# A change to a kernel

A Trainium2 kernel in Tile. Each change is traced through the code before it is run; then its result is given, and at the end why.

## The inputs

The reference program's inputs, by name, type and shape:

~~~text
x: float32 [8, 2048, 64]
adj: float32 [2048, 2048]
L0_gnn_H: float32 [2048, 64]
L0_gnn_W: float32 [64, 64]
L0_gnn_W_ind: float32 [64, 64]
L0_gnn_a_node: float32 [64]
L0_gnn_a_gn: float32 [64]
L0_gnn_a_ge: float32 [64]
L0_gnn_fcW: float32 [64, 128]
L0_gnn_fcb: float32 [128]
L0_gnn_av: float32 [128]
L1_gnn_W: float32 [64, 64]
L2_gnn_node_embeddings: float32 [2048, 16]
L2_gnn_weights_pool: float32 [16, 4, 64, 64]
L2_gnn_bias_pool: float32 [16, 64]
L3_gnn_intervention_value: float32 [1, 64]
L3_gnn_W1: float32 [64, 128]
L3_gnn_b1: float32 [64]
L3_gnn_W2: float32 [64, 64]
L3_gnn_b2: float32 [64]
~~~

## The kernel

This version passes the check below. Parts that the changes do not touch are left out, as marked.

~~~python
from contextlib import ExitStack
import concourse.bass as bass
import concourse.tile as tile
from concourse import mybir
from concourse.masks import make_identity, make_upper_triangular
from concourse._compat import with_exitstack
F32 = mybir.dt.float32
F32R = mybir.dt.float32r
BF16 = mybir.dt.bfloat16
I32 = mybir.dt.int32
U32 = mybir.dt.uint32
U8 = mybir.dt.uint8
# ... lines 13 to 15 left out
PSUM = bass.MemoryType.PSUM
# ... lines 17 to 49 left out
):
    nc = tc.nc
    B, N, F = out.shape
    E = h_nt.shape[2]
    D = emb.shape[1]
    P = 128
    NT = N // P
    NP = B // 2
    C = 512
    NCH = N // C
    JT = C // P
    BF = B * F
    assert 2 * F == P and 2 * E == P and B == 8 and N % C == 0 and BF == C
    const = ctx.enter_context(tc.tile_pool(name="const", bufs=1))
    dram = ctx.enter_context(tc.tile_pool(name="dram", bufs=1, space=DRAM))
    adj_pool = ctx.enter_context(tc.tile_pool(name="adj", bufs=1, side="right"))
# ... lines 66 to 113 left out
    def split(pool, src, tag, bufs, shape, eng=nc.vector, pin=False):
# ... lines 115 to 118 left out
        kept(eng.tensor_tensor(lo, src, hi.bitcast(F32) if eng is nc.gpsimd else hi, ALU.subtract))
        return hi, lo
    def mm(*args, **kw):
        tc.keep_in_program_order(nc.tensor.matmul(*args, **kw))
    def transpose(dst, src):
        tc.keep_in_program_order(nc.tensor.transpose(dst, src, ident))
    ident = const.tile([P, P], F32, name="ident")
    make_identity(nc, ident)
    ident_r = const.tile([P, P], F32R, name="ident_r")
    nc.vector.tensor_copy(ident_r, ident)
    ones = const.tile([P, P], F32, name="ones")
    nc.vector.memset(ones, 1.0)
    neg_half = const.tile([P, 32], F32, name="neg_half")
    nc.vector.memset(neg_half, -0.5)
    dinv = const.tile([P, NT], F32, name="dinv")
    fcav = const.tile([P, 2, 2, P], F32, name="fcav")
    flat = fcav.rearrange("p i b f -> p (i b f)")
    fc2, bd_ind, av2 = flat[:, 0:P], flat[:, P:2 * P], flat[:, 2 * P:2 * P + F]
    fcb_col, av_col = flat[:, 2 * P + F:2 * P + F + 1], flat[:, 2 * P + F + 1:2 * P + F + 2]
    age = flat[:, 2 * P + F + 2:2 * P + 2 * F + 2]
    MIX = 2 * P + 2 * F + 2
    wrong = const.tile([P, 7], F32, name="wrong")
    nc.vector.memset(wrong, 0.0)
    va_scope = ExitStack()
    va = va_scope.enter_context(tc.tile_pool(name="va", bufs=1))
    hy_scope = ExitStack()
    hy = hy_scope.enter_context(tc.tile_pool(name="hy", bufs=1))
    tab2 = hy.tile([P, C], F32R, name="tab2")
    ts2 = hy.tile([P, 16], F32R, name="ts2")
    order = hy.tile([P, NT], U32, name="order")
    def staged(name):
        return va.tile([P, JT, P], F32, tag="x", name=name, bufs=2)
    def load_adj(t, g):
        tc.keep_in_program_order(nc.gpsimd.dma_start(adj[t][g], adj_t[t * P:(t + 1) * P, cols(g, N // 2)]))
    def adj_c(t, c):
        return adj[t][c // 2][:, cols(c % 2)]
    def onto_diagonal(t, eng, op):
        block = adj_c(t, t // JT)[:, cols(t % JT, P)]
        eng.tensor_tensor(block, block.bitcast(F32), ident, op)
    ones_r = hy.tile([P, P], F32R, name="ones_r")
    nc.vector.tensor_copy(ones_r, ones)
    number = hy.tile([P, 12], F32, name="number")
    for i in range(12):
        nc.gpsimd.memset(number[:, i:i + 1], -1.0 - i)
    deg4 = hy.tile([P, C], F32, name="deg4")
    HROW = BF + 8 + E
    hs_hbm = dram.tile([N, HROW], F32, name="hs_hbm")
    x1_hbm = [dram.tile([P, NT, P], F32, name=f"x1_hbm{p}") for p in range(NP)]
    x2_hbm = [dram.tile([P, NT, P], F32, name=f"x2_hbm{p}") for p in range(NP - 1)]
    inv_hbm = dram.tile([P, N], F32, name="inv_hbm")
    gs_hbm = dram.tile([N, BF], F32, name="gs_hbm")
    u0_hbm = [dram.tile([P, N], F32, name=f"u0_hbm{p}") for p in range(NP)]
    terms = [dram.tile([NP * P, N], F32, name=f"{name}_hbm") for name in ("xt", "u1", "u2", "u3")]
    xt_hbm, u1_hbm, u2_hbm, u3_hbm = ([a[p * P:(p + 1) * P, :] for p in range(NP)] for a in terms)
    est_hbm = dram.tile([P, N], F32, name="est_hbm")
    adj_hbm = dram.tile([8, P, N], F32, name="adj_hbm")
    wst_hbm = dram.tile([P, F // 2, P], F32, name="wst_hbm")
    y_hbm = dram.tile([N // 256, F, B, 4, F], F32, name="y_hbm")
    xb_hbm = dram.tile([NP, P, NT, P], F32, name="xb_hbm")
    x3_hbm = dram.tile([NP, P, NT, P], F32, name="x3_hbm")
    bias_hbm = dram.tile([P, NT, F], F32, name="bias_hbm")
    XT, XB = 1, NP
    def adj_tile(pool, t):
        return [pool.tile([P, N // 2], F32R, name=f"adj{t}_{g}") for g in range(2)]
    LEND, LENT = 7, 8
    def column_halves(a):
        return [a[:, cols(g, N // 2)] for g in range(2)]
    def lent_tiles():
        tiles = []
        for i in range(2):
            more = adj_pool.tile([P, LENT // 2, N], F32R, tag=f"more{i}", name="adj_more")
            tiles += [column_halves(more[:, k, :]) for k in range(LENT // 2)]
        return tiles
    adj = [adj_tile(adj_pool, t) for t in range(LEND)] + lent_tiles()
    hrows = {}
    def fetch_rows(t):
        if t < NT and t not in hrows:
            hrows[t] = hy.tile([P, HROW], F32, tag="hrow", name="hrow", bufs=4)
            tc.keep_in_program_order(nc.gpsimd.indirect_dma_start(
                out=hrows[t], out_offset=None, in_=hs_hbm[:],
# ... lines 199 to 206 stand in the diff
            nc.scalar.copy(slot[i * E:(i + 1) * E, :], pt)
        one_hot[t] = []
        for s in range(sum(n > t for n in SLOT_TILES)):
            o = hrp.tile([P, P], F32R, tag="o", name="o", bufs=17)
            if t == 0:
                tc.keep_in_program_order(
                    nc.vector.tensor_scalar(o, slot, float(s + 1), None, op0=ALU.is_equal)
                )
            else:
                far = hy.tile([P, P], BF16, tag="far", name="far", bufs=2)
                nc.scalar.activation(far, slot, AF.Abs, bias=number[:, s:s + 1])
                nc.scalar.activation(o, far, AF.Relu, bias=1.0, scale=-1.0)
            one_hot[t].append(o)
    def load_x(dst, p, c, eng=nc.sync):
        load = eng.dma_start(dst, x_n[p, c])
        if eng is nc.gpsimd:
            tc.keep_in_program_order(load)
    pending = []
    def later(n, f):
        pending.append([n, f])
    soon = []
    def after(n, f, *more):
        soon.append([n, lambda: (f(), after(*more) if more else None)])
    def tick():
        for e in pending + soon:
            e[0] -= 1
        while pending and pending[0][0] <= 0:
            pending.pop(0)[1]()
        for e in [e for e in soon if e[0] <= 0]:
            soon.remove(e)
            e[1]()
    places = {}
    xc, part = {}, {}
    mixed, free = set(), set()
    def fetch(p, c, eng=nc.sync):
        xc[p, c] = staged("xc")
        load_x(xc[p, c], p, c, eng)
    def parts(p, c):
        part[c] = split(va, xc.pop((p, c)), f"v{c}", 1, [P, JT, P], nc.gpsimd, p == 0)
    def products():
        deg1 = hy.tile([P, NT], F32, name="deg1")
        def degrees(g):
            du = pph.tile([P, 2, C], F32, tag="ph", name=f"du{g}", bufs=2)
            for t in range(NT):
                for i in range(2):
                    mm(
                        du[:, i, :], lhsT=ones_r, rhs=adj_c(t, 2 * g + i), start=t == 0, stop=t == NT - 1
                    )
                    yield
            for i in range(2):
                c = 2 * g + i
                r = slice(c * P // NCH, (c + 1) * P // NCH)
                evacuate(deg4[r, :], du[r, i, :])
        def inverses():
            pdc = places["small"]([P, JT, P], "pdc")
            for j in range(JT):
                transpose(pdc[:, j, :], deg4[:, cols(j, P)])
            pdc = pdc.rearrange("p j (c r) -> p c j r", c=NCH)[:, :, :, 0]
            d1 = deg1.rearrange("p (c j) -> p c j", c=NCH)
            nc.vector.tensor_scalar(d1, pdc, 1.0, None, op0=ALU.add)
            nc.gpsimd.tensor_tensor(dinv, deg1, neg_half[:, :NT], ALU.pow)
            nc.vector.tensor_scalar(d1, pdc, 1.0, None, op0=ALU.max)
            nc.vector.reciprocal(deg1, deg1)
            for _ in range(20):
                yield
            for c in range(NCH):
                pt = places["small"]([P, C], "pinv")
                for j in range(JT):
                    k = c * JT + j
                    transpose(pt[:, cols(j, P)], deg1[:, k:k + 1].to_broadcast([P, P]))
# ... lines 277 to 283 stand in the diff
                own = (2 * g, 2 * g + 1)
                ug = pph.tile([P, 2, C], F32, tag="ph", name="ug", bufs=2)
                u = {c: ug[:, c % 2, :] for c in own}
                turning = inverses() if p == 0 and g == 1 else iter(())
                for t in range(NT):
                    for i in range(2):
                        for c in own:
                            mm(
                                u[c], lhsT=part[t // JT][i][:, t % JT, :], rhs=adj_c(t, c),
                                start=t == 0 and i == 0, stop=t == NT - 1 and i == 1,
                            )
                            tick()
                            if t > 1:
                                next(turning, None)
                            yield
                    if p == NP - 1 and g == 1 and t % JT == JT - 1:
                        first_parts(t // JT, free)
                    if p + 1 < NP and t % JT == JT - 1:
                        c = t // JT
                        if g == 1:
                            parts(p + 1, c)
                        if g == 1 and c < 2 or g == 0 and c >= 2:
                            fetch(p + 1, (c + 2) % NCH)
                if p == NP - 1:
                    for t in range(g * NT // 2, (g + 1) * NT // 2):
                        onto_diagonal(t, nc.gpsimd, ALU.add)
                for c in own:
                    ut = va.tile([P, C], F32, tag="ut", name="ut", bufs=2)
                    nc.scalar.copy(ut, u[c])
                    nc.sync.dma_start(u0_hbm[p][:, cols(c)], ut)
                if p == 0 and g == 0:
                    yield from degrees(0)
                    yield from degrees(1)
    def fill(n):
        for _ in range(n):
            if next(filler, None) == "wait":
                tick()
    def first_parts(c, where):
        where.add(c)
        if c in mixed and c in free:
            l1_parts(0, c)
    ph_scope = ExitStack()
    pph = ph_scope.enter_context(tc.tile_pool(name="ph", bufs=1, space=PSUM))
    with tc.tile_pool(name="pa_ps", bufs=1, space=PSUM) as pps:
        pa_scope = ExitStack()
        pa = pa_scope.enter_context(tc.tile_pool(name="pa", bufs=1))
        xs_scope = ExitStack()
        xs = xs_scope.enter_context(tc.tile_pool(name="xs", bufs=1, side="right"))
        seen_x = pa.tile([P, 1], F32, name="seen_x")
        firsts = pa.tile([P, 2 * P + 6], F32, name="firsts")
        w0t, a2 = firsts[0:F, 0:P], firsts[0:F, P:P + 2]
        bd66 = firsts[:, P + 2:].rearrange("p (b f) -> p b f", b=2)
        nc.scalar.dma_start(firsts, first)
        m_n = pa.tile([P, NT, E], F32, name="m_n")
        nc.sync.dma_start(m_n, h_nt)
        m_en = pa.tile([P, 2 * HROW], F32, tag="st", name="m_en", bufs=3)[:, 0:2 * C]
        nc.scalar.dma_start(m_en, h_e2)
        xt = {}
        def fetch_xt(t):
            if t < NT:
                if t % (2 * XB) < XB:
                    xt[t] = xs.tile([P, NP, P], F32, tag="xt", name="xt", bufs=XB)
                else:
                    xt[t] = va.tile([P, NP, P], F32, tag=("v2h", "v2l", "v3h", "v3l")[t % XB], name="xt", bufs=1)
                nc.sync.dma_start(xt[t], x_t[t])
        for t in range(2 * XB):
            fetch_xt(t)
        so_scope = ExitStack()
        so = so_scope.enter_context(tc.tile_pool(name="so", bufs=1))
        tri = so.tile([P, P], BF16, name="tri")
        make_upper_triangular(nc, tri, 1.0, diag=False)
        ones_b = so.tile([P, P], BF16, name="ones_b")
        nc.vector.memset(ones_b, 1.0)
        iota = so.tile([P, P], BF16, name="iota")
        nc.gpsimd.iota(iota, [[1, P]], base=0, channel_multiplier=0, allow_small_or_imprecise_dtypes=True)
        row = so.tile([P, 1], F32, name="row")
        nc.gpsimd.iota(row, [[1, 1]], base=0, channel_multiplier=1, allow_small_or_imprecise_dtypes=True)
        caps = so.tile([P, BINS], F32, name="caps")
        for s in range(BINS):
            nc.gpsimd.memset(caps[:, s:s + 1], float(P * SLOT_TILES[s]) if s < len(SLOT_TILES) else 0.0)
# ... lines 364 to 375 left out
        pw = pps.tile([P, 2], F32, tag="sm", name="pw", bufs=2)
# ... lines 377 to 394 left out
        pr = pps.tile(bins, F32, tag="sm", name="pr", bufs=2)
# ... lines 396 to 407 left out
        pc = pps.tile([P, BINS], F32, tag="sm", name="pc", bufs=2)
# ... lines 409 to 417 left out
        pcm = pcm.rearrange("p k (t e) -> p (k t) e", e=E)
        mt = so.tile([P, 2 * C], BF16, name="mt")
        nc.vector.tensor_scalar(mt, m_en, 0.0, None, op0=ALU.is_gt)
        for t in range(NT // 2):
            for k in range(2):
                r = slice(k * E, (k + 1) * E)
# ... lines 424 to 426 left out
        slot = pa.tile([P, NT, E], BF16, name="slot")
        nc.vector.tensor_tensor(slot, pcm, m_n, ALU.mult)
        def place():
# ... lines 430 to 450 left out
            po = pps.tile([P, 2, NT], F32, tag="sm", name="po", bufs=2)
# ... lines 452 to 464 left out
        seen = pa.tile([P, NT, B, 2], F32, name="seen")
        pagg = pps.tile([P, C], F32, tag="agg", name="pagg", bufs=1)
        G = B // 2
        for t in range(NT):
# ... lines 469 to 487 left out
            lr = pa.tile([P, B], F32, tag="lr", name="lr", bufs=2)
# ... lines 489 to 506 left out
            for k in range(2):
                nc.tensor.matmul(
                    pagg[k * E:(k + 1) * E, 0:G * (F + 1)], lhsT=m_n[:, t, :], rhs=ex[:, k].rearrange("p g c -> p (g c)"),
                    start=t == 0, stop=t == NT - 1,
                )
            if t in paced:
                behind(seen[:, t, 0, 0:1])
                load_adj(paced[t], 0)
            if t in (9, 11):
                parts(0, (t - 9) // 2)
        nc.vector.tensor_reduce(
            wrong[:, 2:3], seen.rearrange("p t b c -> p (t b c)"), AX.X, ALU.max, apply_absolute_value=True
        )
        xs_scope.close()
        adj_end = ctx.enter_context(tc.tile_pool(name="adj_end", bufs=1, side="right"))
        adj += [adj_tile(adj_end, t) for t in range(NT - XT, NT)]
        fetch_rows(0)
        fetch_rows(1)
        for c in (2, 3):
            fetch(0, c)
            parts(0, c)
        for t in range(len(paced) + 5, NT):
            load_adj(t, 0)
        to_load = [(t, 1) for t in range(NT)]
        pa_scope.close()
        hrp_scope = ExitStack()
        hrp = hrp_scope.enter_context(tc.tile_pool(name="hrp", bufs=1))
        ta_scope = ExitStack()
        ta = ta_scope.enter_context(tc.tile_pool(name="ta", bufs=1, side="right"))
        places["small"] = lambda shape, name: pps.tile(shape, F32, tag="sm", name=name, bufs=2)
        filler = products()
        fill(8)
        gv = pagg[:, 0:G * (F + 1)].rearrange("p (g c) -> p g c", c=F + 1)
        den = ta.tile([P, G], F32, name="den")
        nc.vector.tensor_scalar(den, gv[:, :, F], 1.0e-30, None, op0=ALU.max)
        nc.vector.reciprocal(den, den)
        agg = ta.tile([P, G, F], F32, name="agg")
        nc.vector.tensor_tensor(agg, gv[:, :, 0:F], den[:, :, None].to_broadcast([P, G, F]), ALU.mult)
        he = ta.tile([P, G, F], F32, name="he")
        nc.scalar.activation(he, agg, AF.Exp)
        nc.vector.tensor_scalar(he, he, -1.0, None, op0=ALU.add)
        nc.vector.scalar_tensor_tensor(he, agg, 0.0, he, op0=ALU.max, op1=ALU.min)
        pht = pps.tile([P, 2, P], F32, tag="sm", name="pht", bufs=2)
        for q in range(2):
            transpose(pht[:, q, :], he[:, 2 * q:2 * q + 2, :].rearrange("p b f -> p (b f)"))
        fill(4)
        het = ta.tile([P, 2, P], F32, name="het")
        nc.scalar.copy(het, pht)
        tf = ta.tile([P, 2, 2, P], F32, name="tf")
        for b in range(2):
            s = slice(b * F, (b + 1) * F)
            pf = pps.tile([P, 2, P], F32, tag="sm", name="pf", bufs=2)
            mm(pf, lhsT=fc2[s, :], rhs=het[s], start=True, stop=True)
            nc.scalar.activation(tf[:, b], pf, AF.Tanh, bias=fcb_col)
        fill(4)
        tab = ta.tile([P, G, F], F32, name="tab")
        tsm = ta.tile([P, 2, G], F32, name="tsm")
        sc = ta.tile([P, 2, G], F32, name="sc")
        nc.vector.tensor_tensor(tab, agg, age[:, None, :].to_broadcast([P, G, F]), ALU.mult)
        nc.vector.tensor_reduce(sc[:, 0, :], tab, AX.X, ALU.add)
        nc.vector.tensor_scalar(sc[:, 0, :], sc[:, 0, :], CLIP, -CLIP, op0=ALU.min, op1=ALU.max)
        nc.scalar.activation(tsm[:, 0, :], sc[:, 0, :], AF.Exp, scale=-1.0)
        nc.vector.scalar_tensor_tensor(
            tab, agg, 1.0, tsm[:, 0, :, None].to_broadcast([P, G, F]), op0=ALU.add, op1=ALU.mult
        )
        lower, upper = slice(0, E), slice(E, P)
        def stack(dst, src, name, pin):
            kept = tc.keep_in_program_order if pin else lambda i: i
            rounded = ta.tile(list(src.shape), F32R, name=name)
            kept(nc.scalar.copy(dst[lower, 0], src[lower]))
            kept(nc.scalar.copy(rounded[upper], src[upper]))
            kept(nc.scalar.copy(dst[lower, 1], src[upper]))
            kept(nc.vector.tensor_tensor(dst[upper, 0], src[lower], dst[lower, 0], ALU.subtract))
            kept(nc.vector.tensor_tensor(dst[upper, 1], src[upper], rounded[upper], ALU.subtract))
        stack(tab2.rearrange("p (k n) -> p k n", k=2), tab.rearrange("p g f -> p (g f)"), "tabr", False)
        pse = pps.tile([P, 2, 2], F32, tag="sm", name="pse", bufs=2)
        for q in range(2):
            for b in range(2):
                mm(pse[:, q, b:b + 1], lhsT=tf[:, b, q, :], rhs=av_col, start=True, stop=True)
        nc.vector.tensor_scalar(
            sc[:, 1, :], pse.rearrange("p q b -> p (q b)"), CLIP, -CLIP, op0=ALU.min, op1=ALU.max
        )
        nc.scalar.activation(tsm[:, 1, :], sc[:, 1, :], AF.Exp)
        nc.vector.tensor_reduce(
            wrong[:, 3:4], sc.rearrange("p i b -> p (i b)"), AX.X, ALU.max, apply_absolute_value=True
# ... lines 592 to 598 stand in the diff
    mp0 = mix_scope.enter_context(tc.tile_pool(name="mix0", bufs=1, side="right"))
    with ExitStack() as pb_scope:
        pps = pb_scope.enter_context(tc.tile_pool(name="pb_ps", bufs=1, space=PSUM))
        places["small"] = lambda shape, name: pps.tile(shape, F32, tag="mm", name=name, bufs=3)
        pl = pb_scope.enter_context(tc.tile_pool(name="pl", bufs=1))
        def begin(t):
            k = tiles.index(t)
            for ahead in tiles[k + 2:k + 4]:
                fetch_rows(ahead)
            hrow = hrows.pop(t)
# ... lines 609 to 615 stand in the diff
            nc.vector.tensor_tensor(
                R[:, 0:S], ps[:, 0:S, 0, :], hrow[:, None, BF:BF + 8].to_broadcast([P, S, B]), ALU.add
            )
            nc.vector.tensor_reduce(R[:, S], ps[:, 0:S, 1, :].rearrange("p s b -> p b s"), AX.X, ALU.add)
            nc.vector.reciprocal(R[:, 0:S + 1], R[:, 0:S + 1])
            co = pl.tile([P, 12, B], F32, tag="co", name="co", bufs=2)
# ... lines 622 to 633 stand in the diff
                for i, (l, r) in enumerate(((ident_r, both[0]), (ident_r, both[1]), (ohs[s], tab2))):
                    mm(pz, lhsT=l, rhs=r, start=i == 0, stop=i == 2)
                if s == 0 and k + 1 < NT:
                    fill(3)
                    now = begin(tiles[k + 1])
                fill(5)
                for _ in range(2):
# ... lines 641 to 657 stand in the diff
                in_=acc.rearrange("p b f -> p (b f)"), in_offset=None,
            )
    hrp_scope.close()
    hy_scope.close()
    lp_scope = ExitStack()
    lp = lp_scope.enter_context(tc.tile_pool(name="l1", bufs=1))
    mp = mix_scope.enter_context(tc.tile_pool(name="mix", bufs=1, side="right"))
    lps_scope = ExitStack()
    lps = lps_scope.enter_context(tc.tile_pool(name="l1_ps", bufs=1, space=PSUM))
    bd_w1 = on_diagonal(lp.tile([P, P], F32, name="bd_w1"), w1_t)
    w1_m = lp.tile([P, 1], F32, name="w1_m")
    centre(bd_w1, w1_m)
    bp = lp.tile([D, F], F32, name="bp")
    nc.sync.dma_start(bp, b_pool)
    nc.vector.tensor_reduce(w1_m[0:D], bp, AX.X, ALU.add)
    nc.vector.scalar_tensor_tensor(bp, w1_m[0:D].to_broadcast([D, F]), -1.0 / F, bp, op0=ALU.mult, op1=ALU.add)
    def wide(c):
        return slice(c * JT, (c + 1) * JT)
    uts, invs, gts, gns, inds, tts, rs = {}, {}, {}, {}, {}, {}, {}
    xn, done, stored, due = [], [0] * NP, set(), set()
    pin = tc.keep_in_program_order
    def normalized(pool, r, dst, centred, then):
        groups = 2 * JT
        r, dst = grouped(r), grouped(dst)
        wide_r = [P, groups, F]
        var, vare, rstd, mean = (
            pool.tile([P, groups], F32, tag=f"ln_{n}", name=f"ln_{n}", bufs=2) for n in "verm"
        )
        xc = pool.tile(wide_r, F32, tag="ln_c", name="ln_c", bufs=1)
        squares, src = (xc, r) if centred else (r, xc)
        def square():
            if not centred:
                pin(nc.vector.tensor_reduce(mean, r, AX.X, ALU.add))
                pin(nc.vector.scalar_tensor_tensor(
                    xc, mean[:, :, None].to_broadcast(wide_r), -1.0 / F, r, op0=ALU.mult, op1=ALU.add
                ))
            pin(nc.scalar.activation(squares, src, AF.Square))
        def power():
            pin(nc.vector.tensor_reduce(var, squares, AX.X, ALU.add))
            pin(nc.vector.tensor_scalar(vare, var, 1.0 / F, EPS, op0=ALU.mult, op1=ALU.add))
            pin(nc.gpsimd.tensor_tensor(rstd, vare, neg_half[:, :groups], ALU.pow))
        def scale():
            pin(nc.vector.tensor_tensor(dst, src, rstd[:, :, None].to_broadcast(wide_r), ALU.mult))
            then()
        return square, 5, power, 9, scale
    steps = NP * NCH
    def mix_load(i):
        if i < steps:
            p, c = divmod(i, NCH)
            uts[i] = mp0.tile([P, C], F32, tag="ut0", name="ut0", bufs=2)
            nc.sync.dma_start(uts[i], u0_hbm[p][:, cols(c)])
            invs[i] = mp0.tile([P, C], F32, tag="inv0", name="inv0", bufs=2)
            nc.sync.dma_start(invs[i], inv_hbm[:, cols(c)])
    def mix_ind(i):
        pi = lps.tile([P, C], F32, tag="mm", name="pi", bufs=4)
        mm(pi, lhsT=bd_ind, rhs=uts.pop(i), start=True, stop=True)
        inds[i] = mp.tile([P, C], F32, tag="ind", name="ind", bufs=3)
        inv = invs.pop(i)
        after(3, lambda: pin(nc.vector.tensor_tensor(inds[i], pi, inv, ALU.mult)))
    def mix_g(i):
        p, c = divmod(i, NCH)
        gn = mp.tile([P, JT, P], F32, tag="gn", name="gn", bufs=2)
        nc.sync.dma_start(
            gn, gs_hbm.rearrange("(p t) f -> p t f", t=NT)[:, wide(c), p * P:(p + 1) * P]
        )
        gns[i] = gn
        pg = lps.tile([P, C], F32, tag="mm", name="pg", bufs=4)
        for j in range(JT):
            transpose(pg[:, cols(j, P)], gn[:, j, :])
        gts[i] = mp.tile([P, C], F32, tag="gt", name="gt", bufs=2)
        pin(nc.scalar.activation(gts[i], pg, AF.Identity, bias=-1.0))
    def mix_x(i):
        if i < steps:
            rs[i] = mp.tile([P, JT, P], F32, tag="r", name="r", bufs=2)
            load_x(rs[i], *divmod(i, NCH))
    def mix_scores(i):
        t1 = []
        for src in (inds[i], gts[i]):
            for b in range(2):
                s = slice(b * F, (b + 1) * F)
                pf = lps.tile([P, C], F32, tag="mm", name="pf", bufs=4)
# ... lines 739 to 750 left out
        pd = lps.tile([P, C], F32, tag="mm", name="pd", bufs=4)
# ... lines 752 to 761 left out
        pt = lps.tile([P, C], F32, tag="mm", name="pt", bufs=4)
# ... lines 763 to 793 left out
        po = lps.tile([P, JT, P], F32, tag="mm", name="po", bufs=4)
# ... lines 795 to 871 left out
    xnp = ctx.enter_context(tc.tile_pool(name="xnp", bufs=1, side="right"))
# ... lines 873 to 876 left out
    ap_ = ap_scope.enter_context(tc.tile_pool(name="apt", bufs=1))
# ... lines 878 to 894 left out
        pb = lps.tile([P, JT, F], F32, tag="mm", name="pb", bufs=4)
# ... lines 896 to 914 left out
    for _ in filler:
# ... lines 916 to 920 left out
    def apt_tile(c, t):
        s = lps.tile([P, C], F32, tag="mm", name="s", bufs=4)
        mm(s, lhsT=el[:, cols(t, P)], rhs=er[c], start=True, stop=True)
        pt = va.tile([P, C], F32, tag=("v0h", "v0l", "v1h", "v1l")[t % 4], name="pt", bufs=1)
        nc.scalar.activation(pt, s, AF.Exp)
        nc.vector.tensor_scalar(pt, pt, 1.0, None, op0=ALU.max)
        if t == 0:
            accs[c] = lp.tile([P, C], F32, tag="r", name="acc", bufs=2) if c else va.tile([P, C], F32, tag="v2h", name="acc", bufs=1)
# ... lines 929 to 933 left out
        sums = lps.tile([P, C], F32, tag="mm", name="sums", bufs=4)
        mm(sums, lhsT=ones, rhs=accs.pop(c), start=True, stop=True)
# ... lines 936 to 943 left out
    for i, (c, t) in enumerate(order_ct):
        ahead += [apt_tile(*ct) for ct in order_ct[i + 2:i + 3]]
        pt = ahead.pop(0)
        if t == 0:
            ug = [pph.tile([P, 2, C], F32, tag="ph", name="ua", bufs=2) for _ in range(2)]
# ... lines 949 to 980 left out
        pn = lps.tile([P, JT, P], F32, tag="mm", name="pn", bufs=4)
# ... lines 982 to 985 left out
        pt = lps.tile([P, C], F32, tag="mm", name="pt", bufs=4)
# ... lines 987 to 1081 left out
    def centred_raw(k):
# ... lines 1083 to 1089 left out
        def both():
# ... lines 1091 to 1099 left out
        return (
            [lambda i=i: add_up(i) for i in range(4)] + [both] + [lambda r=r: subtract(r) for r in parts_w]
# ... lines 1102 to 1151 left out
    def load_unit(u):
        c, k = divmod(u, 2)
        t = xnp.tile([P, B, Q], F32, tag=f"xn{(3, 0, 1)[u % 3]}", name="xg")
# ... lines 1155 to 1165 left out
        return lps.tile([P, C], F32, tag="mm", name=name, bufs=4)
    def first_h(p, c, h, kept=lambda i: i):
        pt = bank("pt")
# ... lines 1169 to 1187 left out
    for _ in filler:
# ... lines 1189 to 1199 left out
    def form(g, s):
# ... lines 1201 to 1204 left out
        else:
            banks = [wps.tile([P, 2, Q], F32, tag="one", name="pw", bufs=2) for _ in range(2)]
# ... lines 1207 to 1222 left out
    py = {}
    def multiply(g, v):
# ... lines 1225 to 1227 left out
        both = py[v - v % 2]
        for i in range(4):
            for j in range(4):
                n = O4 * j + 4 * v + i
                mm(
                    both[32 * j:32 * (j + 1), v % 2, i], lhsT=xg[2 * c + k][:, n], rhs=w_four[k][:, n],
                    start=k == 0 and i == 0, stop=k == 1 and i == 3,
                )
        if v % 2 and k:
            dst = sums_2[:, c % 2, 4 * v - 4:4 * v + 4, hf * H:(hf + 1) * H]
            src = both.rearrange("p a i m o -> p (a i) m o")
            for m in range(4):
                picks.append(lambda m=m: pick(dst, src[:, :, m, :], m, m == 0))
    def chunk_end(c):
# ... lines 1242 to 1264 left out
        def power(h):
            var, rstd = (l2.tile([P, B], F32, tag=f"ln_{n}", name=f"ln_{n}", bufs=2) for n in "vr")
            pin(nc.vector.tensor_reduce(var, grouped(xs[h]), AX.X, ALU.add))
            pin(nc.vector.tensor_scalar(var, var, 1.0 / F, EPS, op0=ALU.mult, op1=ALU.add))
            pin(nc.gpsimd.tensor_tensor(rstd, var, neg_half[:, :B], ALU.pow))
            stds.append(rstd)
        def scale():
            for h in range(2):
                r, y = stds[h][:, :, None].to_broadcast([P, B, F]), grouped(ys[h])
# ... lines 1274 to 1326 left out
    def return_adj(tiles, eng):
        for t in tiles:
# ... lines 1329 to 1353 left out
        pm = lps.tile([P, 3, P], F32, tag="mm", name="pm", bufs=4)
# ... lines 1355 to 1358 left out
        pm1 = lps.tile([P, 1], F32, tag="mm", name="pm1", bufs=4)
        mm(pm1, lhsT=bd_v, rhs=b2c, start=True, stop=True)
# ... lines 1361 to 1366 left out
        po = lps.tile([P, JT, P], F32, tag="mm", name="po", bufs=4)
# ... lines 1368 to 1408 left out
                pl = lps.tile([1, 1], F32, tag="mm", name="pl", bufs=4)
# ... lines 1410 to 1417 left out
    def opening():
        uo = [pph.tile([P, 2, C], F32, tag="ph", name="u", bufs=2) for _ in range(2)]
# ... lines 1420 to 1423 left out
        def passes(tiles):
            for g in range(2):
                for t in tiles:
# ... lines 1427 to 1437 left out
        for n, _ in enumerate(work):
# ... lines 1439 to 1448 left out
        for n, _ in enumerate(passes([*range(LEND, 12)])):
# ... lines 1450 to 1455 left out
        for n, _ in enumerate(passes([*range(12, NT)])):
# ... lines 1457 to 1549 left out
):
    nc = tc.nc
    B, N, F = x.shape
    E = h_en.shape[0]
    D = emb.shape[1]
    P = 128
    NT = N // P
    NP = B // 2
    C = 512
    NCH = N // C
    JT = C // P
    assert 2 * F == P and 2 * E == P and fc_w.shape[1] == P and B % 2 == 0 and N % C == 0
# ... lines 1562 to 1566 left out
    for b in range(B):
# ... lines 1568 to 1606 left out
    def to_rows(psum, tag, bufs, tiles):
        t = psum.tile([P, C], F32, tag=tag, name=tag, bufs=bufs)
        for j, a in enumerate(tiles):
# ... lines 1610 to 1630 left out
    with ExitStack() as l0:
# ... lines 1632 to 1645 left out
        with ExitStack() as hy:
            keep = hy.enter_context(tc.tile_pool(name="keep", bufs=1))
            h_t, gn_b, c_t, half_ge, neg_ha, one_a = ([] for _ in range(6))
            with tc.tile_pool(name="pre", bufs=1) as pre, tc.tile_pool(
                name="pre_ps", bufs=2, space=PSUM
            ) as pps:
# ... lines 1652 to 1657 left out
                m_ne = pre.tile([P, NT, E], U8, name="m_ne")
                hraw = pre.tile([P, N], F32, tag="lg", name="hraw")
                for b in range(2):
                    nc.scalar.dma_start(hraw[b * E:(b + 1) * E, :], h_en)
                nc.vector.tensor_scalar(m_en, hraw, 0.0, None, op0=ALU.is_gt)
                hraw_n = pre.tile([P, NT, E], F32, tag="cn", name="hraw_n")
                nc.scalar.dma_start(hraw_n, h_ne.rearrange("(t p) e -> p t e", p=P))
                nc.vector.tensor_scalar(m_ne, hraw_n, 0.0, None, op0=ALU.is_gt)
                for p in range(NP):
# ... lines 1667 to 1676 left out
                    for c in range(NCH):
                        tiles = range(c * JT, (c + 1) * JT)
                        pt = to_rows(pps, "tr", 2, [xn[:, p, t, :] for t in tiles])
                        evacuate(x_t[:, cols(c)], pt)
                        ph = pps.tile([P, C], F32, tag="mm", name="ph", bufs=4)
                        nc.tensor.matmul(ph, lhsT=bd_w, rhs=x_t[:, cols(c)], start=True, stop=True)
                        evacuate(ht[:, cols(c)], ph)
                        pn = pps.tile([P, C], F32, tag="mm", name="pn", bufs=4)
                        for j, t in enumerate(tiles):
# ... lines 1686 to 1690 left out
                        pg = pps.tile([P, C], F32, tag="mm", name="pg", bufs=4)
                        nc.tensor.matmul(pg, lhsT=bd_gn, rhs=ht[:, cols(c)], start=True, stop=True)
                        evacuate(gb[:, cols(c)], pg)
                        psc = pps.tile([P, C], F32, tag="mm", name="psc", bufs=4)
# ... lines 1695 to 1706 left out
                    for c in range(NCH):
                        tiles = range(c * JT, (c + 1) * JT)
                        pt = to_rows(pps, "tr", 2, [lg[:, cols(t, P)] for t in tiles])
                        evacuate(al_n[:, c * JT:(c + 1) * JT, :], pt.rearrange("p (t f) -> p t f", f=P))
                    pa = pps.tile([P, P], F32, tag="sm", name="pa")
# ... lines 1712 to 1717 left out
                    pat = pps.tile([P, P], F32, tag="sm", name="pat")
                    nc.tensor.transpose(pat, ag, ident)
                    agg_t = pre.tile([P, E], F32, tag="aggt", name="agg_t")
# ... lines 1721 to 1723 left out
                    hg = keep.tile([P, E], F32, name=f"half_ge{p}")
                    na = keep.tile([P, E], F32, name=f"neg_ha{p}")
                    oa = keep.tile([P, E], F32, name=f"one_a{p}")
# ... lines 1727 to 1729 left out
                    pge = pps.tile([P, E], F32, tag="sm", name="pge")
# ... lines 1731 to 1734 left out
                    he = pre.tile([P, E], F32, tag="he", name="he")
# ... lines 1736 to 1739 left out
                    pf = pps.tile([P, 2, E], F32, tag="sm", name="pf")
                    for b in range(2):
                        nc.tensor.matmul(pf[:, b, :], lhsT=fcz[:, b, :], rhs=he, start=True, stop=True)
                    tf = pre.tile([P, 2, E], F32, tag="tf", name="tf")
                    nc.scalar.activation(tf, pf, AF.Tanh, bias=fcb_col)
                    pse = pps.tile([P, 2, E], F32, tag="sm", name="pse")
# ... lines 1746 to 1749 left out
                    se = pre.tile([P, 2, E], F32, tag="se", name="se")
                    nc.vector.tensor_copy(se, pse)
                    cn = pre.tile([P, NT, 2, E], F32, tag="cn", name=f"cn{p}")
                    nc.gpsimd.memset(cn, NEG)
                    for b in range(2):
                        nc.vector.copy_predicated(
                            cn[:, :, b, :], m_ne, se[:, b:b + 1, :].to_broadcast([P, NT, E])
# ... lines 1757 to 1760 left out
                    wide = [P, NT * 2, E]
# ... lines 1762 to 1767 left out
                    for c in range(NCH):
                        tiles = range(c * JT, (c + 1) * JT)
                        pt = to_rows(
                            pps, "tr", 2, [cn[:, t].rearrange("p b e -> p (b e)") for t in tiles]
                        )
                        evacuate(ct[:, cols(c)], pt)
            W = 2 * C
            with tc.tile_pool(name="edge", bufs=1) as ep, tc.tile_pool(
                name="edge_ps", bufs=2, space=PSUM
            ) as eps:
                pick = ep.tile([P, E, 2, F], F32, name="pick")
                for b in range(2):
                    nc.vector.tensor_copy(
                        pick[:, :, b, :],
                        ident[:, b * E:(b + 1) * E][:, :, None].to_broadcast([P, E, F]),
                    )
                for p in range(NP):
                    for hf in range(N // W):
                        acc = eps.tile([P, W], F32, tag="acc", name=f"acc{p}_{hf}")
                        for e in range(E):
                            cb = eps.tile([P, W], F32, tag="cb", name="cb")
                            for k in range(2):
                                nc.tensor.matmul(
                                    cb[:, cols(k)], lhsT=pick[:, e].rearrange("p b f -> p (b f)"),
# ... lines 1792 to 1808 left out
                            nc.vector.tensor_tensor(v, v, cb, ALU.mult)
                            for k in range(2):
                                nc.tensor.matmul(
                                    acc[:, cols(k)], lhsT=ident, rhs=v[:, cols(k)],
                                    start=e == 0, stop=e == E - 1,
                                )
                        g = ep.tile([P, W], F32, tag="d", name="g", bufs=2)
                        nc.vector.tensor_scalar(g, acc, -1.0, None, op0=ALU.add)
                        nc.sync.dma_start(g_hbm[p][:, cols(hf, W)], g)
        adj_pool = ctx.enter_context(tc.tile_pool(name="adj", bufs=1, side="right"))
# ... lines 1819 to 1824 left out
        def product(psum, lhs, plus_identity=False):
            u = [psum.tile([P, C], F32, tag=f"u{c}", name=f"u{c}", bufs=1) for c in range(NCH)]
# ... lines 1827 to 1840 left out
        with tc.tile_pool(name="deg_b", bufs=1) as dbp:
            inv_deg = dbp.tile([P, N], F32, name="inv_deg")
            with tc.tile_pool(name="deg", bufs=1) as dp, tc.tile_pool(
# ... lines 1844 to 1863 left out
            with tc.tile_pool(name="mix", bufs=1) as mp, tc.tile_pool(
# ... lines 1865 to 1873 left out
                        pi = mps.tile([P, C], F32, tag="mm", name="pi", bufs=4)
# ... lines 1875 to 1880 left out
                                pf = mps.tile([P, C], F32, tag="mm", name="pf", bufs=4)
# ... lines 1882 to 1885 left out
                        pd = mps.tile([P, C], F32, tag="mm", name="pd", bufs=4)
# ... lines 1887 to 1898 left out
    with tc.tile_pool(name="l1", bufs=1) as lp, tc.tile_pool(name="l1_ps", bufs=1, space=PSUM) as lps:
# ... lines 1900 to 1909 left out
                po = lps.tile([P, JT, P], F32, tag="mm", name="po", bufs=4)
# ... lines 1911 to 1920 left out
    with tc.tile_pool(name="l2c", bufs=1) as cp:
# ... lines 1922 to 1924 left out
        with tc.tile_pool(name="apt", bufs=1) as ap_:
# ... lines 1926 to 1930 left out
            with tc.tile_pool(name="max_ps", bufs=1, space=PSUM) as xps:
# ... lines 1932 to 1958 left out
            with tc.tile_pool(name="apt_ps", bufs=1, space=PSUM) as aps:
                for c in range(NCH):
                    u = [aps.tile([P, C], F32, tag=f"u{p}", name=f"u{p}") for p in range(NP)]
                    acc = ap_.tile([P, C], F32, tag="acc", name="acc", bufs=2)
                    for t in range(NT):
                        s = aps.tile([P, C], F32, tag="s", name="s", bufs=3)
                        nc.tensor.matmul(s, lhsT=et[:, cols(t, P)], rhs=et[:, cols(c)], start=True, stop=True)
                        pt = ap_.tile([P, C], F32, tag="pt", name="pt", bufs=4)
# ... lines 1967 to 1970 left out
                        if t == 0:
                            nc.gpsimd.tensor_copy(acc, pt)
                        else:
                            nc.gpsimd.tensor_tensor(acc, acc, pt, ALU.add)
# ... lines 1975 to 1979 left out
                    nc.tensor.matmul(psum_row, lhsT=ones, rhs=acc, start=True, stop=True)
# ... lines 1981 to 1986 left out
        with tc.tile_pool(name="l2", bufs=1) as lp, tc.tile_pool(name="l2_ps", bufs=1, space=PSUM) as lps:
# ... lines 1988 to 1994 left out
            for p in range(NP):
# ... lines 1996 to 2003 left out
                for c in range(NCH):
                    tiles = range(c * JT, (c + 1) * JT)
# ... lines 2006 to 2008 left out
                    pt = to_rows(lps, "tr", 1, [xn[:, p, t, :] for t in tiles])
                    for b in range(2):
                        evacuate(xg[b][0:F, 0, :], pt[halves[b], :])
                    pt = to_rows(lps, "tr", 1, [u1n[:, t, :] for t in tiles])
# ... lines 2013 to 2039 left out
    with tc.tile_pool(name="l3", bufs=1) as lp, tc.tile_pool(name="l3_ps", bufs=1, space=PSUM) as lps:
# ... lines 2041 to 2070 left out
                        ph = lps.tile([P, C], F32, tag="mm", name="ph", bufs=4)
# ... lines 2072 to 2075 left out
                        po = lps.tile([P, JT, P], F32, tag="mm", name="po", bufs=4)
# ... lines 2077 to 2111 left out
def kernel(**inputs):
# ... lines 2113 to 2118 left out
    B, N, F = a["x"].shape
    xt = a["x"].reshape(B // 2, 2, N // 128, 128, F).transpose(2, 1, 4, 0, 3).reshape(N // 128, 2 * F, B // 2, 128)
    xn = a["x"].reshape(B // 2, 2, N // 512, 4, 128, F).transpose(0, 2, 4, 3, 1, 5)
    xn = xn.reshape(B // 2, N // 512, 128, 4, 2 * F)
# ... lines 2123 to 2187 left out
~~~

## The check

Each version is built for the chip and then run in the instruction-level simulator with its race detector on. The run must end, and the outputs must be finite and agree with the reference within bounds. A version can fail by a data race, a semaphore race, a deadlock, NaN or inf, wrong values, a read of memory that it has not written, or a refusal by the build. The simulator fills memory that was never written with NaN and refuses most reads of bytes that still belong to an earlier tile. Tile gives a tile its slot at its first write; tiles of one tag take their slots in the order in which the code first writes them, while other ready work may be reordered; a deadlock over slots is found when the kernel is built. The race detector takes semaphore waits and drains, with what follows from them, as order. Queue order serves between TensorE's matmuls and transposes, except in the row-tile case below; on another engine it does not order a compute instruction's write after an earlier compute instruction's read, whatever the distance. It also counts as data races, when nothing orders them, two engines on one PSUM bank and 32-partition quadrant, reads included; two matmuls from different row tiles of one tiling mode into one bank and quadrant; and two Pool instructions in which different Q7 cores both read or both write the same 16 partitions, the cores being counted from each operand's start partition. A wait on an engine's compute instruction covers its earlier compute instructions. Most reads of SBUF or PSUM bytes last written under another tensor's name are refused, padding included.

## Change 1, to the kernel above

~~~diff
--- before.py
+++ after.py
@@ -199,8 +199,7 @@
                 in_offset=bass.IndirectOffsetOnAxis(ap=order[:, t:t + 1], axis=0),
             ))
     one_hot = {}
-    def slots(t, psum, tag, bufs):
-        pt = psum.tile([E, P], F32, tag=tag, name="pslot", bufs=bufs)
+    def slots(t, pt):
         transpose(pt, hrows[t][:, BF + 8:])
         slot = hy.tile([P, P], BF16, tag="slot", name="slot", bufs=2)
         for i in range(2):
@@ -277,7 +276,7 @@
                 row = va.tile([P, C], F32, tag="ut", name="inv", bufs=2)
                 nc.scalar.copy(row, pt)
                 nc.sync.dma_start(inv_hbm[:, cols(c)], row)
-                for _ in range(4):
+                for _ in range(12):
                     yield
         for p in range(NP):
             for g in range(2):
@@ -592,7 +591,7 @@
         )
         nc.vector.tensor_scalar(wrong[:, 2:4], wrong[:, 2:4], LIMIT, None, op0=ALU.is_gt)
         stack(ts2.rearrange("p (i k g) -> p k i g", i=2, k=2), tsm, "tsr", True)
-        slots(0, pps, "sm", 2)
+        slots(0, pps.tile([E, P], F32, tag="sm", name="pslot", bufs=2))
         fill(4)
         ta_scope.close()
     mix_scope = ExitStack()
@@ -609,7 +608,8 @@
             both = split(hrp, hrow[:, 0:BF], "hr", 2, [P, BF], nc.vector if t == 0 else nc.gpsimd, t == 0)
             ohs = one_hot.pop(t)
             S = len(ohs)
-            ps = pps.tile([P, 12, 2, B], F32, tag="ps", name="ps", bufs=1)
+            side = pps.tile([P, C], F32, tag="ps", name="ps", bufs=1)
+            ps = side[:, 0:12 * 2 * B].rearrange("p (s i b) -> p s i b", i=2, b=B)
             for s, o in enumerate(ohs):
                 mm(ps[:, s].rearrange("p i b -> p (i b)"), lhsT=o, rhs=ts2, start=True, stop=True)
             R = pl.tile([P, 13, B], F32, tag="R", name="R", bufs=2)
@@ -622,12 +622,12 @@
             nc.vector.tensor_tensor(
                 co[:, 0:S], ps[:, 0:S, 1, :], R[:, S:S + 1, :].to_broadcast([P, S, B]), ALU.mult
             )
-            return S, both, ohs, R, co
+            return S, both, ohs, R, co, side[0:E, C - P:]
         tiles = [*range(NT - 2), NT - 1, NT - 2]
         now = begin(0)
-        slots(tiles[1], pps, "mm", 3)
+        slots(tiles[1], now[-1])
         for k, t in enumerate(tiles):
-            S, both, ohs, R, co = now
+            S, both, ohs, R, co, _ = now
             acc = pl.tile([P, B, F], F32, tag="acc", name="acc", bufs=2)
             for s in range(S):
                 pz = pps.tile([P, C], F32, tag="mm", name="pz", bufs=3)
@@ -641,17 +641,17 @@
                     if to_load:
                         load_adj(*to_load.pop(0))
                 if s == max(0, S - 5) and k + 2 < NT:
-                    slots(tiles[k + 2], pps, "mm", 3)
+                    slots(tiles[k + 2], now[-1])
                 z = pz.rearrange("p (b f) -> p b f", f=F)
                 nc.vector.tensor_tensor(z, z, R[:, s, :, None].to_broadcast([P, B, F]), ALU.mult)
                 y = pl.tile([P, B, F], F32, tag="y", name="y", bufs=3)
                 nc.scalar.activation(y, z, AF.Exp, bias=-1.0)
-                nc.vector.scalar_tensor_tensor(y, z, 1.0, y, op0=ALU.max, op1=ALU.min)
+                nc.vector.scalar_tensor_tensor(z, z, 1.0, y, op0=ALU.max, op1=ALU.min)
                 cb = co[:, s, :, None].to_broadcast([P, B, F])
                 if s == 0:
-                    nc.vector.tensor_tensor(acc, y, cb, ALU.mult)
+                    nc.vector.tensor_tensor(acc, z, cb, ALU.mult)
                 else:
-                    nc.vector.tensor_tensor(y, y, cb, ALU.mult)
+                    nc.vector.tensor_tensor(y, z, cb, ALU.mult)
                     nc.gpsimd.tensor_tensor(acc, acc, y, ALU.add)
             nc.gpsimd.indirect_dma_start(
                 out=gs_hbm[:], out_offset=bass.IndirectOffsetOnAxis(ap=order[:, t:t + 1], axis=0),
~~~

### Trace

1. Hunks in order.
- `slots` takes a ready PSUM access pattern `pt` instead of pool, tag and bufs.
- `inverses()` yields 12 times after each chunk instead of 4; this touches the pacing of the `inv_hbm` writes.
- The first call passes `pps.tile([E, P], ..., tag="sm")`.
- `begin` makes `side` `[P, 512]` F32 under tag `ps` (bufs=1), with `ps` a view of its first columns.
- `begin` also returns `side[0:E, C - P:]`, and both other `slots` calls write there.
- The inner loop writes max/min back into PSUM `z`, and reads `z` in the multiplies by `cb`.

2. Sizes. From `adj`: LEND 7 + LENT 8 = 15 entries, then `adj_tile(adj_end, t) for t in range(NT - XT, NT)` adds one. Index t matches only if NT = 16. So N = 2048, NCH = 4 and JT = 4. B = 8, F = 64, E = 64, BF = 512.

3. First `slots` call. The tile is `[64,128]` under `sm`, first written by the transpose inside `slots`, and `scalar.copy` reads it. Tag, size and order of first write are unchanged. Closed.

4. PSUM space. `side` is 512 × 4 = 2048 bytes, one bank. The old `ps` was 12·2·8·4 = 768 bytes, padded to a bank. `pb_ps` has 1 + 3 = 4 banks, and `ph` has 2 tiles of 2 banks = 4. The total is 8 of 8, as before.

5. Sharing of the bank. `ps` occupies columns 0 to 191 and `pt` columns 384 to 511 on partitions 0 to 63. Can the transpose clear written-bits that a later access needs? The Trainium skill's PSUM page says a `first_mm` write clears bits but not data over the bank × quadrants. Every `ps` matmul is `start=True, stop=True`, so no sum is open and nothing accumulates later. The data of `ps` stays. Closed.

6. Collision in that bank. TensorE writes `ps`; VectorE reads it for R and co in `begin`; the transpose comes later in the trace; then ScalarE copies `pt`. All four are on the one tensor `side`, and Tile orders cross-engine pairs on a bank within a tensor. The transpose therefore follows the VectorE reads, and the ScalarE copies follow the transpose. ScalarE and VectorE reads cannot meet.

7. Lifetime of `side`, bufs=1.
- Start: `begin(0)`, then `slots(tiles[1], now[-1])` uses side 0.
- k=0, s=0: `begin(tiles[1])` takes side 1. It needs side 0's copies finished, and those depend on nothing later.
- At `s == max(0, S - 5)`, `slots(tiles[2], now[-1])` uses side 1. If S ≤ 5, this is the same trip, after `now = begin(...)`.
- Middle k=7: `begin(tiles[8])`, then `slots(tiles[9])` in that side.
- k=14: `begin(tiles[15])`; `k + 2 < 16` is false, so no call. k=15 does neither.
No old side is touched after a new one's first write, so no slot cycle arises.

8. In-place `z`. `scalar_tensor_tensor(z, z, 1.0, y, ...)` has one PSUM tensor input (z), one SBUF input (y) and an F32 PSUM output, which is legal for VectorE. The exp on ScalarE reads z before the overwrite, and y carries its result, so the order follows from the data. The values are the same expression as before. `tensor_tensor(acc, z, cb)` again has one PSUM input. `tensor_tensor(y, z, cb)` rewrites y after its VectorE read, on a tracked tile. Closed.

9. The pacing of `inverses()`. It is driven only by `next(turning, None)`, under `if t > 1`, inside `for t`, `for i in range(2)`, `for c in own`, with `turning = inverses() if p == 0 and g == 1`. The steps available are t = 2..15, i.e. 14 trips × 2 × 2 = 56. Nothing after the loop over t drains `turning`; the `onto_diagonal` and `ut` lines follow directly, and the next group sets `turning = iter(())`.

10. Yields needed. The pdc part runs in step 1 and stops at yield 1; `for _ in range(20)` covers steps 1 to 20. No yield stands inside the transposes or the `row` lines.
- Before the change, chunk bodies ran at steps 21, 25, 29 and 33. All are below 56.
- After it, chunk 0 runs at step 21 (yields 21 to 32), chunk 1 at step 33 (yields 33 to 44), and chunk 2 at step 45 (yields 45 to 56). Chunk 3 would run at step 57.

11. Is there a 57th step? The first is at t=2, i=0, c=2; the last at t=15, i=1, c=3, number 14·4 = 56. `for _ in filler:` drains `products`, but that generator advances `turning` only in those 56 places. So the body for c=3 never runs: no `pinv` transposes, no copy, and no `nc.sync.dma_start(inv_hbm[:, cols(3)], row)`.

12. Who else writes `inv_hbm[:, 1536:2048]`? The printed lines hold one writer, in `inverses`. Its reader is `mix_load(i)`: `nc.sync.dma_start(invs[i], inv_hbm[:, cols(c)])`. For i = 3, `divmod(3, 4)` gives p=0, c=3, so it reads exactly those columns. The same happens at i = 7, 11 and 15. `mix_ind` multiplies `pi` by that tile into `inds`. The DRAM columns were never written and hold the simulator's NaN fill.

13. Weighing. The PSUM sharing and in-place rewrite close on Tile's per-bank ordering and operand legality. The missing fourth chunk is a trace-time count, 57 needed against 56 given, so it is certain on every schedule. The first symptom to be expected is the DMA reading never-written columns of `inv_hbm`. If that read were let through, NaN in `inds` would be the next symptom. The forecast is a read of memory never written.

Verdict before the run: it reads memory that it has not written, or goes out of bounds (chance of passing: 4 in 100).

### Result

The version produced NaN or inf.

~~~text
NonfiniteError: inv_hbm_115 has 65536 nan elements, 100%
~~~

## Trying a fix

Steps 10 to 12 found it: `inverses()` gets 56 advances and chunk 3 needs the 57th. The message's 65536 NaN elements, 100%, are 128 × 512, one whole `inv_hbm[:, cols(3)]` read by `mix_load`. The spacing must satisfy 21 + 3n ≤ 56, so n is at most 11.

~~~diff
--- before.py
+++ after.py
@@ -277,5 +277,5 @@
                 nc.scalar.copy(row, pt)
                 nc.sync.dma_start(inv_hbm[:, cols(c)], row)
-                for _ in range(12):
+                for _ in range(11):
                     yield
         for p in range(NP):
~~~

With 11 yields the four chunk bodies run at advances 21, 32, 43 and 54, all within 56, so every column of `inv_hbm` is written. No slot is added. The remaining risk is a fault the NaN hid: the shared `side` bank or the in-place `z`, both of which Tile should order across engines. The later chunks now borrow `mm` slots at other trips, but each borrowing ends with its own copy, so passing is likely. Chance of passing: 87 in 100.

The patched version passed the check.

The run confirms the cure: all four chunk bodies are now emitted. It does not show which instruction raised the message, so "read by `mix_load`" is the likely reading and not a proven one. The patch gives up one yield of the new gap and leaves 11. Draining `turning` after the loop over t would be another place. The shared `side` bank and the in-place `z` were not tested alone, and the patched version was not run on a chip.

## Why change 1 failed

The rule comes from the code: Python executes a generator only as far as it is advanced, so an instruction behind the last advance is never built. Before the change the shorter gap put the last body at advance 33, well inside the loop.

A chip would be harmed too (not run): the code never stores these columns, so `inds` would be computed from whatever the HBM held.

The trace in hindsight. Steps 9 to 11 decided it by their count of advances, and step 12 led to the exact columns. Step 13 and the verdict forecast the wrong kind of failure: a read of unwritten memory first, with NaN only afterwards, in `inds`. The run reported NaN in the `inv_hbm` elements themselves. The result settles step 12's doubt about an unseen writer of those columns: none had filled them before the reported access. The trace named no second fault. The patched version keeps the shared `side` bank and the in-place `z`, and its pass supports steps 5 to 8 as far as the check reaches.

To carry over. When a change spaces out a generator that emits instructions and is advanced a fixed number of times, count the advances available against the one at which its last body runs, and look for a drain afterwards.
